# A change to a kernel

A Trainium2 kernel in raw Bass. Each change is traced through the code before it is run; then its result is given, and at the end why.

## The inputs

From the reference program:

~~~python
kernel_name = 'mk_macaron_d1_jaxref_r8_a2d548'
~~~

The reference program's inputs, by name, type and shape:

~~~text
L0_attn_x: float32 [16, 256, 128]
L0_attn_ln_w: float32 [128]
L0_attn_ln_b: float32 [128]
L0_attn_wq: float32 [16, 128, 8]
L0_attn_wk: float32 [16, 128, 8]
L0_attn_wv: float32 [16, 128, 8]
L0_attn_wo: float32 [128, 128]
L0_ffn_ln1_weight: float32 [128]
L0_ffn_ln1_bias: float32 [128]
L0_ffn_ln2_weight: float32 [128]
L0_ffn_ln2_bias: float32 [128]
L0_ffn_qkv_weight: float32 [256, 128]
L0_ffn_proj_weight: float32 [128, 128]
L0_ffn_router_weight: float32 [128, 8]
L0_ffn_moe_w1: float32 [8, 128, 512]
L0_ffn_moe_w2: float32 [8, 512, 128]
~~~

## The kernel

This version passes the check below. Parts that the changes do not touch are left out, as marked.

~~~python
from contextlib import ExitStack
import numpy as np
import concourse.bass as bass
from concourse import mybir
F32 = mybir.dt.float32
BF16 = mybir.dt.bfloat16
U32 = mybir.dt.uint32
I32 = mybir.dt.int32
ALU = mybir.AluOpType
ACT = mybir.ActivationFunctionType
AX = mybir.AxisListType
P = 128
EPS = 1e-5
HEADS, HD = 16, 8
SCALE = HD ** -0.5
NEG = -1e30
CREDIT = 32
def done(n):
    return n + (1 + CREDIT)
class Chain:
    def __init__(self, engine, sem):
        self.engine, self.sem, self.n = engine, sem, 0
    def __call__(self, ins):
        self.n += 1
        ins.then_inc(self.sem, 1)
        self.engine.wait_ge(self.sem, self.n)
def ahead_of(engine, count, ahead, rest):
    ahead(0, 0)
    with engine.Fori(0, count // 2 - 1) as i:
        for u in range(2):
            ahead(i * 2 + (u + 1), 1 - u)
            rest(i * 2 + u, u)
    ahead(count - 1, 1)
    rest(count - 2, 0)
    rest(count - 1, 1)
def bcast(ap, axis, n):
    wide = ap.unsqueeze(axis)
    shape = list(wide.shape)
    shape[axis] = n
    return wide.broadcast_to(shape)
def macaron_kernel(nc, x, at_ln_w, at_ln_b, wq, wk, wv, wo, ln1_w, ln1_b, ln2_w, ln2_b,
                   qkv_w, proj_w, router_w, moe_w1, moe_w2, out, stages=3):
    S, B, D = x.shape
    NT = S * B // P
    HALVES = B // P
    E, _, FF = moe_w1.shape
    FC = FF // P
    CAP = -(-S * B * 2 * 5 // (4 * E))
    CH = 2 * P
    NCH = CAP // CH
# ... lines 51 to 53 left out
    ROW = D + 4
    TOKEN, FIRST = D, D + 1
    N = S * B
    queues = [nc.dram_tensor(f"queue{i}", [E * CAP, ROW], F32).ap() for i in range(2)]
    answers = nc.dram_tensor("answers", [2 * N, D], F32).ap()
    q_parts = nc.dram_tensor("q_parts", [S, 3, D, B], BF16).ap()
    k_parts = nc.dram_tensor("k_parts", [S, 3, D, B], BF16).ap()
    zero_rows = nc.dram_tensor("zero_rows", [3, HEADS * B], BF16).ap()
    ctx = ExitStack()
    with ctx:
        def sb(name, shape, dt=F32):
            return ctx.enter_context(nc.sbuf_tensor(name, shape, dt))
        taken = []
        def sem(name):
            taken.append(nc.alloc_semaphore(name))
            return taken[-1]
        def recycle_semaphores():
            nc.clear_and_free_semaphores(taken)
            taken.clear()
            nc.all_engine_barrier()
        banks = [ctx.enter_context(nc.psum_tensor(f"bank{i}", [P, 512], F32)) for i in range(2)]
        st_ps = [ctx.enter_context(nc.psum_tensor(f"pair{i}", [P, 2, 512], F32)) for i in range(2)]
        banks += [ctx.enter_context(nc.psum_tensor(f"bank{i}", [P, 512], F32)) for i in (2, 3)]
        X = sb("X", [P, NT, D])
# ... lines 78 to 80 left out
        V = sb("V", [P, NT, D])
# ... lines 82 to 90 left out
        before = sb("before", [P, P])
# ... lines 92 to 106 left out
        filled = nc.alloc_semaphore("filled")
# ... lines 108 to 174 left out
            def _(pe):
                pe.wait_ge(loads, 16 * 14)
                pe.wait_ge(consts, 4)
                for i in range(2):
                    pe.transpose(banks[0][:, i * P:(i + 1) * P], qkv_in[i], ident[:, :])
                pe.transpose(banks[0][:, 2 * P:3 * P], proj_in, ident[:, :]).then_inc(wt_ps, 1)
# ... lines 181 to 195 left out
        def inverse_sqrt(chain, y, ve, t):
            dve = chain.engine
            chain(dve.tensor_scalar(y.bitcast(I32), ve.bitcast(I32), -0.5, float(0x5F3759DF), ALU.mult, ALU.add))
            for _ in range(3):
                chain(dve.scalar_tensor_tensor(t, y, -0.5, y, ALU.mult, ALU.mult))
                chain(dve.tensor_tensor(t, t, ve, ALU.mult))
                chain(dve.scalar_tensor_tensor(y, t, 1.5, y, ALU.add, ALU.mult))
        def norm_factors(chain, a, b, double):
            dve = chain.engine
            var, ve, t = (x_[:, a:b] for x_ in tiny[0:3])
            me, mo = stats[:, a:b, 1], stats[:, a:b, 4]
            chain(dve.tensor_tensor(t, me, mo, ALU.subtract))
            chain(dve.scalar_tensor_tensor(t, t, 0.25, t, ALU.mult, ALU.mult))
            chain(dve.tensor_tensor(var, stats[:, a:b, 2], stats[:, a:b, 5], ALU.add))
            chain(dve.scalar_tensor_tensor(var, var, 1.0 / D, t, ALU.mult, ALU.add))
            chain(dve.tensor_tensor(t, me, mo, ALU.add))
            chain(dve.tensor_scalar(mean[:, a:b], t, 0.5, None, ALU.mult))
            chain(dve.tensor_scalar(ve, var, EPS, None, ALU.add))
            inverse_sqrt(chain, r0[:, a:b], ve, t)
            if double:
                chain(dve.tensor_tensor(var, var, r0[:, a:b], ALU.mult))
                chain(dve.tensor_tensor(var, var, r0[:, a:b], ALU.mult))
                chain(dve.tensor_scalar(ve, var, EPS, None, ALU.add))
                inverse_sqrt(chain, r01[:, a:b], ve, t)
                chain(dve.tensor_tensor(r01[:, a:b], r01[:, a:b], r0[:, a:b], ALU.mult))
        def input_norm(dve, own):
            norm_factors(Chain(dve, own), 0, NT, True)
        sc = [sb(f"sc{i}", [P, HALVES, S, HEADS]) for i in range(4)]
        reduced = [sb(f"reduced{i}", [P, 512]) for i in range(2)]
        attnT = [sb(f"attnT{i}", [P, B]) for i in range(2)]
        mx = sb("mx", [P, HALVES, HEADS])
        den = sb("den", [P, HALVES, HEADS])
        logits = sb("logits", [P, NT, E])
        picks = [sb(f"pick{i}", [P, NT, E]) for i in range(2)]
        ranks = sb("ranks", [P, NT, E])
        tops = [sb(f"top{i}", [P, NT]) for i in range(2)]
        second = sb("second", [P, NT])
        gaps = sb("gaps", [P, NT])
        place = [sb(f"place{i}", [P, NT]) for i in range(2)]
        work = [sb(f"work{i}", [P, NT, E]) for i in range(2)]
        gate = [sb(f"gate{i}", [P, NT]) for i in range(2)]
        put_at = [sb(f"put_at{i}", [P, NT], U32) for i in range(2)]
        picked = sb("picked", [P, NT, E], BF16)
        picked_before = sb("picked_before", [P, E], BF16)
        answer_at = [sb(f"answer_at{i}", [P, 2], U32) for i in range(NCH)]
        choice = [sb(f"choice{i}", [P, 2]) for i in range(2)]
        w1s = [prodQ[0][:, 2 * i:2 * i + 2, :].rearrange("p a b -> p (a b)") for i in range(2)]
        w2s = [prodQ[0][:, 4 + 2 * i:6 + 2 * i, :].rearrange("p a (c f) -> p (a c) f", f=D) for i in range(2)]
        hidden = [prodQ[1][:, 4 * i:4 * i + 4, :] for i in range(2)]
        xe = [prodQ[1][:, 8 + 2 * i:10 + 2 * i, :].rearrange("p a b -> p (a b)")[:, 0:2 * ROW]
              .rearrange("p (a f) -> p a f", a=2) for i in range(2)]
        xeT = [prodQ[1][:, 12 + i, :] for i in range(2)]
        ye = [prodQ[1][:, 14 + i, :] for i in range(2)]
        def ffn_half(half, last):
            L = f"f{half}"
            def sm(name):
                return sem(f"{L}_{name}")
            queue = queues[half]
            G = NT // 4
            z_ready, zT_ps, zT_ready, qk_ps, q_copied, k_copied, v_ps, v_copied = credited = [
                sm(n) for n in ("z_ready", "zT_ps", "zT_ready", "qk_ps", "q_copied", "k_copied", "v_ps", "v_copied")]
            ln_own, coef = sm("ln_own"), sm("coef")
            shift = tiny[1]
            pz = [banks[0], banks[1]]
            pqk, pv = st_ps, [banks[2], banks[3]]
            with nc.Block() as block:
                @block.sync
                def _(sp):
                    for c in credited:
                        sp.sem_inc(c, CREDIT)
                @block.vector
                def _(dve):
                    def normalise(n, u):
                        dve.wait_ge(zT_ps, done(n - 2))
                        for k in range(4):
                            j = n * 4 + k
                            ins = dve.tensor_scalar(stageZ[u][:, k, :], X[:, bass.ds(j, 1), :],
                                                    mean[:, bass.ds(j, 1)], r01[:, bass.ds(j, 1)],
                                                    ALU.subtract, ALU.mult)
                        ins.then_inc(z_ready, 1)
                    def keep_k(n, u):
                        dve.wait_ge(qk_ps, done(n))
                        dve.tensor_copy(kT[:, bass.ds(n * 2, 2), :],
                                        pqk[u][:, 1, :].rearrange("p (s b) -> p s b", s=2)).then_inc(k_copied, 1)
                    input_norm(dve, ln_own)
                    dve.scalar_tensor_tensor(shift[:, :], mean[:, :], -1.0, r0[:, :], ALU.mult, ALU.mult)\
                       .then_inc(coef, 1)
                    ahead_of(dve, G, normalise, keep_k)
                @block.tensor
                def _(pe):
                    def turn(n, u):
                        pe.wait_ge(z_ready, done(n))
                        pe.wait_ge(zT_ready, done(n - 2))
                        for k in range(4):
                            ins = pe.transpose(pz[u][:, k * P:(k + 1) * P], stageZ[u][:, k, :], ident[:, :])
                        ins.then_inc(zT_ps, 1)
                    def project(n, u):
                        pe.wait_ge(zT_ready, done(n))
                        pe.wait_ge(q_copied, done(n - 2))
                        pe.wait_ge(k_copied, done(n - 2))
                        pe.matmul(pqk[u][:, 0, :], WqT[:, :], stageT[u][:, :], start=True, stop=True)
                        pe.matmul(pqk[u][:, 1, :], WkT[:, :], stageT[u][:, :], start=True, stop=True).then_inc(qk_ps, 1)
                        pe.wait_ge(v_copied, done(n - 2))
                        for k in range(4):
                            ins = pe.matmul(pv[u][:, k * P:(k + 1) * P], stageT[u][:, k * P:(k + 1) * P],
                                            WvT[:, :], start=True, stop=True)
                        ins.then_inc(v_ps, 1)
                    ahead_of(pe, G, turn, project)
                @block.scalar
                def _(act):
                    def scale(n, u):
                        act.wait_ge(zT_ps, done(n))
                        act.wait_ge(v_ps, done(n - 2))
                        act.activation(stageT[u][:, :], pz[u][:, :], ACT.Identity, bias=lnp[:, 1:2],
                                       scale=lnp[:, 0:1]).then_inc(zT_ready, 1)
                    def keep_qv(n, u):
                        act.wait_ge(qk_ps, done(n))
                        act.activation(qT[:, bass.ds(n * 2, 2), :],
                                       pqk[u][:, 0, :].rearrange("p (s b) -> p s b", s=2), ACT.Copy).then_inc(q_copied, 1)
                        act.wait_ge(v_ps, done(n))
                        act.activation(V[:, bass.ds(n * 4, 4), :],
                                       pv[u][:, :].rearrange("p (k f) -> p k f", k=4), ACT.Copy)\
                           .then_inc(v_copied, 1)
                        for k in range(4):
                            j = n * 4 + k
                            act.activation(H2[:, bass.ds(j, 1), :], X[:, bass.ds(j, 1), :], ACT.Identity,
                                           bias=shift[:, bass.ds(j, 1)], scale=r0[:, bass.ds(j, 1)])
                    act.wait_ge(coef, 1)
                    ahead_of(act, G, scale, keep_qv)
            groups = [(s, g) for s in range(S) for g in range(s // 8 + 1)]
            first = {s: groups.index((s, 0)) for s in range(S)}
            n_groups = {s: s // 8 + 1 for s in range(S)}
            def units(s, g):
                return min(4, s // 2 + 1 - 4 * g)
            prod_ready, red_ps, red_sb, tr_ps, sc_ready, centred, exped = (
                sm(n) for n in ("prod_ready", "red_ps", "red_sb", "tr_ps", "sc_ready", "centred", "exped"))
            probs_ready, pv_ready, pv_used, o_sb, y_ps, added, own = (
                sm(n) for n in ("probs_ready", "pv_ready", "pv_used", "o_sb", "y_ps", "added", "own"))
            pO, pY = st_ps[0][:, 0, :], st_ps[0][:, 1, :]
            BATCH = [(0, 8), (8, 16), (16, 24), (24, 28), (28, 32)]
            BATCHES = len(BATCH)
            ln2_own, queue_own, choice_own, placed = sm("ln2_own"), sm("queue_own"), sm("choice_own"), sm("placed")
            factors_ready = sm("factors_ready")
            z2_ready, z2T_ps, z2T_ready, lg_ps, lg_copied, picked_ready, ranks_ps, ranks_copied, \
                counted_before, scattered = (sm(n) for n in (
                    "z2_ready", "z2T_ps", "z2T_ready", "lg_ps", "lg_copied", "picked_ready", "ranks_ps",
                    "ranks_copied", "counted_before", "scattered"))
            pz2, plog = st_ps[1][:, 0, :], st_ps[1][:, 1, :]
            NORM = ROUTE = (9, 13, 17, 19, 21)
            RANK = (11, 15, 18, 20, 22)
            CHOOSE = (10, 14, 18, 20, 22)
            PLACE = (20, 22)
            LAGS = RANK[-1] + 1
            assert all(n == b // HALVES - 1 + 6 for n, (_, b) in zip(NORM, BATCH))
            def due(steps, i, do):
                if i in steps:
                    do(steps.index(i))
            POOLED = 3
            def normalised(engine, m):
                for j in range(*BATCH[m]):
                    ins = engine.tensor_scalar(Z2[:, j, 0:D], H2[:, j, :], mean[:, j:j + 1], r0[:, j:j + 1],
                                               ALU.subtract, ALU.mult)
                    if j % 4 == 3:
                        ins.then_inc(z2_ready, 1)
            def over_experts(chain, out_, values):
                engine = chain.engine
                if engine is nc.vector:
                    chain(engine.tensor_reduce(out_, values, AX.X, ALU.add))
                    return
                n = E // 2
                while n > 1:
                    chain(engine.tensor_tensor(values[:, :, 0:n], values[:, :, 0:n], values[:, :, n:2 * n], ALU.add))
                    n //= 2
                chain(engine.tensor_tensor(out_, values[:, :, 0], values[:, :, 1], ALU.add))
            def choose(chain, m):
                engine = chain.engine
                a, b = BATCH[m]
                engine.wait_ge(lg_copied, m + 1)
                lg, wk = logits[:, a:b, :], work[0][:, a:b, :]
                for k in range(2):
                    top, r = tops[k][:, a:b], Z2[:, a:b, FIRST] if k == 0 else second[:, a:b]
                    chain(engine.tensor_reduce(top, lg, AX.X, ALU.max))
                    chain(engine.tensor_tensor(wk, lg, bcast(top, 2, E), ALU.is_equal))
                    chain(engine.tensor_tensor(wk, wk, bcast(rank_of[:, :], 1, b - a), ALU.mult))
                    chain(engine.tensor_reduce(r, wk, AX.X, ALU.max))
                    chain(engine.tensor_tensor(picks[k][:, a:b, :], wk, bcast(r, 2, E), ALU.is_equal))
                    if k == 0:
                        chain(engine.tensor_scalar(wk, picks[0][:, a:b, :], NEG, None, ALU.mult))
                        chain(engine.tensor_tensor(lg, lg, wk, ALU.add))
                engine.tensor_tensor(picked[:, a:b, :], picks[0][:, a:b, :], picks[1][:, a:b, :], ALU.add)\
                    .then_inc(picked_ready, 1)
                engine.wait_ge(picked_ready, m + 1)
                chain(engine.tensor_tensor(gaps[:, a:b], tops[1][:, a:b], tops[0][:, a:b], ALU.subtract))
            def find_places(chain, m):
                engine = chain.engine
                a, b = BATCH[m]
                wk, spare, rk = work[0][:, a:b, :], work[1][:, a:b, :], ranks[:, a:b, :]
                engine.wait_ge(counted_before, m + 1)
                engine.wait_ge(ranks_copied, m + 1)
                chain(engine.tensor_scalar(spare, rk, float(CAP), 4.0 * E * CAP, ALU.is_ge, ALU.mult))
                chain(engine.tensor_tensor(wk, rk, spare, ALU.add))
                chain(engine.tensor_tensor(wk, wk, bcast(expert_base[:, :], 1, b - a), ALU.add))
                for k in range(2):
                    chain(engine.tensor_tensor(spare, picks[k][:, a:b, :], wk, ALU.mult))
                    over_experts(chain, place[k][:, a:b], spare)
                    chain(engine.tensor_copy(put_at[k][:, a:b], place[k][:, a:b]))
                engine.sem_inc(placed, 1)
                if m + 1 < BATCHES:
                    n = (b - a) // 2
                    chain(engine.tensor_tensor(spare[:, 0:n, :], picked[:, a:a + n, :], picked[:, a + n:b, :], ALU.add))
                    while n > 1:
                        n //= 2
                        chain(engine.tensor_tensor(spare[:, 0:n, :], spare[:, 0:n, :], spare[:, n:2 * n, :], ALU.add))
                    engine.tensor_tensor(picked_before[:, :], picked_before[:, :], spare[:, 0, :], ALU.add)\
                        .then_inc(counted_before, 1)
                    engine.wait_ge(counted_before, m + 2)
            with nc.Block() as block:
                @block.vector
                def _(dve):
                    chain = Chain(dve, own)
                    def qk_product(s):
                        n = 2 * (s // 2 + 1)
                        if s >= 2:
                            dve.wait_ge(red_ps, first[s - 2] + n_groups[s - 2])
                        dve.tensor_tensor(prodQ[s % 2][:, 0:n, :], bcast(qT[:, s, :], 1, n), kT[:, 0:n, :],
                                          ALU.mult).then_inc(prod_ready, 1)
                    def centre(s):
                        n = s + 1
                        dve.wait_ge(sc_ready, first[s] + n_groups[s])
                        chain(dve.tensor_reduce(mx[:, :, :], sc[s % 4][:, :, 0:n, :].rearrange("p a t h -> p a h t"),
                                                AX.X, ALU.max))
                        dve.tensor_tensor(sc[s % 4][:, :, 0:n, :], sc[s % 4][:, :, 0:n, :], bcast(mx[:, :, :], 2, n),
                                          ALU.subtract).then_inc(centred, 1)
                    def normalise(s):
                        n = s + 1
                        dve.wait_ge(exped, s + 1)
                        chain(dve.tensor_reduce(den[:, :, :], sc[s % 4][:, :, 0:n, :].rearrange("p a t h -> p a h t"),
                                                AX.X, ALU.add))
                        chain(dve.reciprocal(den[:, :, :], den[:, :, :]))
                        dve.tensor_tensor(sc[s % 4][:, :, 0:n, :], sc[s % 4][:, :, 0:n, :], bcast(den[:, :, :], 2, n),
                                          ALU.mult).then_inc(probs_ready, 1)
                    def pv_product(s, a):
                        n = s + 1
                        dve.wait_ge(probs_ready, s + 1)
                        if s:
                            dve.wait_ge(pv_used, 2 * s + a - 1)
                        dve.tensor_tensor(prodV[a][:, 0:n, :].rearrange("p t (h d) -> p t h d", d=HD),
                                          bcast(sc[s % 4][:, a, 0:n, :], 3, HD),
                                          V[:, a:a + 2 * s + 1:2, :].rearrange("p t (h d) -> p t h d", d=HD),
                                          ALU.mult).then_inc(pv_ready, 1)
                    def add(s):
                        dve.wait_ge(y_ps, s + 1)
                        h = H2[:, 2 * s:2 * s + 2, :]
                        dve.tensor_tensor(h, h, pY[:, 0:B].rearrange("p (a f) -> p a f", a=HALVES),
                                          ALU.add).then_inc(added, 1)
                    ln2_chain, queue_chain = Chain(dve, ln2_own), Chain(dve, choice_own)
                    def statistics(m):
                        a, b = BATCH[m]
                        dve.wait_ge(added, b // HALVES)
                        for j in range(a, b):
                            ins = dve.bn_stats(stats[:, j, :], H2[:, j, :])
                        ln2_chain(ins)
                    def factors(m):
                        norm_factors(ln2_chain, *BATCH[m], False)
                        dve.sem_inc(factors_ready, 1)
                        if m >= POOLED:
                            normalised(dve, m)
                    for i in range(LAGS):
                        if i < S:
                            qk_product(i)
                        due(NORM, i, statistics)
                        if 0 <= i - 3 < S:
                            pv_product(i - 3, 0)
                        due(NORM, i, factors)
                        if 0 <= i - 1 < S:
                            centre(i - 1)
                        if 0 <= i - 3 < S:
                            pv_product(i - 3, 1)
                        if 0 <= i - 2 < S:
                            normalise(i - 2)
                        if 0 <= i - 5 < S:
                            add(i - 5)
                        due(CHOOSE, i, lambda k: choose(queue_chain, k))
                        due(PLACE, i, lambda k: find_places(queue_chain, POOLED + k))
                @block.tensor
                def _(pe):
                    def reduce_heads(s):
                        pe.wait_ge(prod_ready, s + 1)
                        for g in range(n_groups[s]):
                            n = first[s] + g
                            if n >= 2:
                                pe.wait_ge(red_sb, n - 1)
                            for j in range(units(s, g)):
                                u = 4 * g + j
                                ins = pe.matmul(banks[n % 2][32 * j:32 * j + 32, :], select[:, :],
                                                prodQ[s % 2][:, 2 * u:2 * u + 2, :].rearrange("p t b -> p (t b)"),
                                                start=True, stop=True)
                            ins.then_inc(red_ps, 1)
                    def to_columns(s):
                        for g in range(n_groups[s]):
                            n = first[s] + g
                            m = 32 * units(s, g)
                            pe.wait_ge(red_sb, n + 1)
                            if n >= 2:
                                pe.wait_ge(sc_ready, n - 1)
                            for c in range(4):
                                ins = pe.transpose(banks[2 + n % 2][:, c * P:c * P + m],
                                                   reduced[n % 2][0:m, c * P:(c + 1) * P], ident[0:m, 0:m])
                            ins.then_inc(tr_ps, 1)
                    def sum_pv(s, a):
                        pe.wait_ge(pv_ready, 2 * s + a + 1)
                        if a == 0 and s:
                            pe.wait_ge(o_sb, s)
                        for t in range(s + 1):
                            ins = pe.matmul(pO[:, a * P:(a + 1) * P], prodV[a][:, t, :], ident[:, :],
                                            start=(t == 0), stop=(t == s))
                        ins.then_inc(pv_used, 1)
                    def project(s):
                        pe.wait_ge(o_sb, s + 1)
                        if s:
                            pe.wait_ge(added, s)
                        for a in range(HALVES):
                            ins = pe.matmul(pY[:, a * P:(a + 1) * P], attnT[s % 2][:, a * P:(a + 1) * P],
                                            WpT[:, :], start=True, stop=True)
                        ins.then_inc(y_ps, 1)
                    def route(m):
                        for g in range(BATCH[m][0] // 4, BATCH[m][1] // 4):
                            pe.wait_ge(z2_ready, g + 1)
                            if g:
                                pe.wait_ge(z2T_ready, g)
                            for k in range(4):
                                ins = pe.transpose(pz2[:, k * P:(k + 1) * P], Z2[:, 4 * g + k, 0:D], ident[:, :])
                            ins.then_inc(z2T_ps, 1)
                            pe.wait_ge(z2T_ready, g + 1)
                            at = 4 * g - BATCH[m][0]
                            if at == 0 and m:
                                pe.wait_ge(lg_copied, m)
                                pe.wait_ge(ranks_copied, m)
                            for k in range(4):
                                ins = pe.matmul(plog[:, (at + k) * E:(at + k + 1) * E], stageT[g % 2][:, k * P:(k + 1) * P],
                                                Wr[:, :], start=True, stop=True)
                            ins.then_inc(lg_ps, 1)
                    def rank(m):
                        pe.wait_ge(picked_ready, m + 1)
                        pe.wait_ge(counted_before, m + 1)
                        a, b = BATCH[m]
                        mine = picked[:, a:b, :].rearrange("p n e -> p (n e)")
                        out_ = plog[:, P:P + (b - a) * E]
                        pe.matmul(out_, beforeb[:, :], mine, start=True, stop=False, skip_group_check=True)
                        for d in range(1, b - a):
                            pe.matmul(out_[:, d * E:], onesb[:, :], mine[:, 0:(b - a - d) * E], start=False, stop=False,
                                      skip_group_check=True)
                        pe.matmul(out_, onesb[:, :], bcast(picked_before[:, :], 1, b - a), start=False, stop=True,
                                  skip_group_check=True).then_inc(ranks_ps, 1)
                    for i in range(LAGS):
                        if i < S:
                            reduce_heads(i)
                        if 0 <= i - 3 < S:
                            sum_pv(i - 3, 0)
                        if i < S:
                            to_columns(i)
                        due(RANK, i, rank)
                        if 0 <= i - 3 < S:
                            sum_pv(i - 3, 1)
                        due(ROUTE, i, route)
                        if 0 <= i - 4 < S:
                            project(i - 4)
                @block.gpsimd
                def _(pool):
                    chain = Chain(pool, queue_own)
                    pool.memset(picked_before[:, :], 0.0).then_inc(counted_before, 1)
                    pool.wait_ge(counted_before, 1)
                    for m in range(BATCHES):
                        if m < POOLED:
                            pool.wait_ge(factors_ready, m + 1)
                            normalised(pool, m)
                            find_places(chain, m)
                        else:
                            pool.wait_ge(placed, m + 1)
                        if m == 0:
                            pool.wait_ge(filled, 16 * 3)
                        for k in range(2):
                            for j in range(*BATCH[m]):
                                pool.indirect_dma_start(
                                    queue, bass.IndirectOffsetOnAxis(ap=put_at[k][:, j:j + 1], axis=0),
                                    Z2[:, j, :], None, bounds_check=E * CAP - 1, oob_is_err=False)\
                                    .then_inc(scattered, 16)
                    pool.wait_ge(scattered, 16 * 2 * NT)
                @block.scalar
                def _(act):
                    def scale_z2(m):
                        for g in range(BATCH[m][0] // 4, BATCH[m][1] // 4):
                            act.wait_ge(z2T_ps, g + 1)
                            if g >= 2:
                                act.wait_ge(lg_ps, g - 1)
                            act.activation(stageT[g % 2][:, :], pz2, ACT.Identity, bias=lnp[:, 3:4],
                                           scale=lnp[:, 2:3]).then_inc(z2T_ready, 1)
                    def keep_logits(m):
                        a, b = BATCH[m]
                        act.wait_ge(lg_ps, b // 4)
                        act.activation(logits[:, a:b, :], plog[:, 0:(b - a) * E].rearrange("p (k e) -> p k e", e=E),
                                       ACT.Copy).then_inc(lg_copied, 1)
                    def keep_ranks(m):
                        a, b = BATCH[m]
                        act.wait_ge(ranks_ps, m + 1)
                        act.activation(ranks[:, a:b, :], plog[:, P:P + (b - a) * E]
                                       .rearrange("p (n e) -> p n e", e=E), ACT.Copy).then_inc(ranks_copied, 1)
                    for i in range(LAGS):
                        if i < S:
                            for g in range(n_groups[i]):
                                n, m = first[i] + g, 32 * units(i, g)
                                act.wait_ge(red_ps, n + 1)
                                if n >= 2:
                                    act.wait_ge(tr_ps, n - 1)
                                act.activation(reduced[n % 2][0:m, :], banks[n % 2][0:m, :], ACT.Copy)\
                                   .then_inc(red_sb, 1)
                        if 0 <= i - 1 < S:
                            s = i - 1
                            act.wait_ge(centred, s + 1)
                            e = sc[s % 4][:, :, 0:s + 1, :]
                            act.activation(e, e, ACT.Exp, scale=SCALE).then_inc(exped, 1)
                        if i < S:
                            for g in range(n_groups[i]):
                                n, m = first[i] + g, units(i, g)
                                act.wait_ge(tr_ps, n + 1)
                                if i >= 4:
                                    act.wait_ge(pv_ready, 2 * (i - 3))
                                for par in range(2):
                                    src = banks[2 + n % 2][:, 2 * par * P:2 * (par + 1) * P]
                                    src = src.rearrange("p (a j h) -> p a j h", a=HALVES, h=32)[:, :, 0:m, 0:HEADS]
                                    t0 = 8 * g + par
                                    ins = act.activation(sc[i % 4][:, :, t0:t0 + 2 * m - 1:2, :], src, ACT.Copy)
                                ins.then_inc(sc_ready, 1)
                        due(ROUTE, i, scale_z2)
                        if 0 <= i - 3 < S:
                            s = i - 3
                            act.wait_ge(pv_used, 2 * s + 2)
                            if s >= 2:
                                act.wait_ge(y_ps, s - 1)
                            act.activation(attnT[s % 2][:, :], pO[:, 0:B], ACT.Copy).then_inc(o_sb, 1)
                        due(ROUTE, i, keep_logits)
                        due(RANK, i, keep_ranks)
            NPAIR, NC2 = E // 2, 2 * NCH
            w_in = [sm(f"w_in{u}") for u in range(2)]
            xe_in = [sm(f"xe_in{u}") for u in range(2)]
            ye_out = [sm(f"ye_out{u}") for u in range(2)]
            counted, choice_own, gap_exp, gate_own = sm("counted"), sm("at_own"), sm("gap_exp"), sm("gate_own")
            xeT_ps, xeT_ready, h_ps, h_ready, y2_ps, y2_copied, ye_free, at_ready = credited = [sm(n) for n in (
                "xeT_ps", "xeT_ready", "h_ps", "h_ready", "y2_ps", "y2_copied", "ye_free", "at_ready")]
            px, py = [banks[0], banks[1]], [banks[2], banks[3]]
            with nc.Block() as block:
                @block.sync
                def _(sp):
                    for c in credited:
                        sp.sem_inc(c, CREDIT)
                    with sp.Fori(0, NPAIR) as i:
                        for u in range(2):
                            sp.wait_ge(y2_ps, done(i * NC2 + (u * NCH - NCH - 1)))
                            sp.dma_start(w1s[u], moe_w1[bass.ds(i * 2 + u, 1), :, :].rearrange("e p f -> p (e f)"))\
                              .then_inc(w_in[u], 16)
                            sp.dma_start(w2s[u], moe_w2[bass.ds(i * 2 + u, 1), :, :]
                                         .rearrange("e (c p) f -> p (e c) f", p=P)).then_inc(w_in[u], 16)
                            for c in range(NCH):
                                n = i * NC2 + (u * NCH + c)
                                q = u * NCH + c
                                sp.wait_ge(xeT_ps, done(n - 2))
                                sp.wait_ge(at_ready, done(n - 2))
                                sp.dma_start(xe[q % 2], queue[bass.ds(n * CH, CH), :]
                                             .rearrange("(a p) f -> p a f", p=P)).then_inc(xe_in[q % 2], 16)
                @block.tensor
                def _(pe):
                    def turn(i, q):
                        i, q = i + q // NC2, q % NC2
                        n, b = i * NC2 + q, q % 2
                        pe.wait_ge(xe_in[b], i * (16 * NCH) + 16 * (q // 2 + 1))
                        pe.wait_ge(xeT_ready, done(n - 2))
                        for a in range(2):
                            ins = pe.transpose(px[b][:, a * P:(a + 1) * P], xe[b][:, a, 0:D], ident[:, :])
                        ins.then_inc(xeT_ps, 1)
                    def up(i, q):
                        i, q = i + q // NC2, q % NC2
                        n, b, u = i * NC2 + q, q % 2, q // NCH
                        pe.wait_ge(xeT_ready, done(n))
                        pe.wait_ge(h_ready, done(n - 2))
                        if q % NCH == 0:
                            pe.wait_ge(w_in[u], i * 32 + 32)
                        for f in range(FC):
                            ins = pe.matmul(st_ps[b][:, :, :].rearrange("p a c -> p (a c)")[:, f * CH:(f + 1) * CH],
                                            w1s[u][:, f * P:(f + 1) * P], xeT[b], start=True, stop=True)
                        ins.then_inc(h_ps, 1)
                    def down(i, q):
                        n, b, u = i * NC2 + q, q % 2, q // NCH
                        pe.wait_ge(h_ready, done(n))
                        pe.wait_ge(y2_copied, done(n - 2))
                        for a in range(2):
                            for f in range(FC):
                                ins = pe.matmul(py[b][:, a * P:(a + 1) * P],
                                                hidden[b][:, f, a * P:(a + 1) * P],
                                                w2s[u][:, f, :], start=(f == 0), stop=(f == FC - 1))
                        ins.then_inc(y2_ps, 1)
                    turn(0, 0)
                    up(0, 0)
                    turn(0, 1)
                    with pe.Fori(0, NPAIR - 1) as i:
                        for q in range(NC2):
                            up(i, q + 1)
                            turn(i, q + 2)
                            down(i, q)
                    for q in range(NC2):
                        if q + 1 < NC2:
                            up(NPAIR - 1, q + 1)
                        if q + 2 < NC2:
                            turn(NPAIR - 1, q + 2)
                        down(NPAIR - 1, q)
                @block.scalar
                def _(act):
                    act.activation(gaps[:, :], gaps[:, :], ACT.Exp).then_inc(gap_exp, 1)
                    with act.Fori(0, NPAIR) as i:
                        for q in range(NC2):
                            n = i * NC2 + q
                            act.wait_ge(h_ps, done(n))
                            act.wait_ge(y2_ps, done(n - 2))
                            act.activation(hidden[q % 2].rearrange("p a b -> p (a b)"),
                                           st_ps[q % 2][:, :, :].rearrange("p a c -> p (a c)"),
                                           ACT.Gelu).then_inc(h_ready, 1)
                @block.vector
                def _(dve):
                    def scale(i, q):
                        n, b = i * NC2 + q, q % 2
                        dve.wait_ge(xeT_ps, done(n))
                        dve.wait_ge(h_ps, done(n - 2))
                        dve.tensor_scalar(xeT[b], px[b][:, 0:CH], lnp[:, 2:3], lnp[:, 3:4],
                                          ALU.mult, ALU.add).then_inc(xeT_ready, 1)
                        i, q = i + q // NC2, q % NC2
                        dve.wait_ge(ye_free, done(n - NCH))
                        dve.tensor_scalar(choice[b][:, :], xe[b][:, :, FIRST],
                                          rank_of[:, bass.ds(i * 2 + q // NCH, 1)], float(N),
                                          ALU.not_equal, ALU.mult).then_inc(choice_own, 1)
                        dve.wait_ge(choice_own, n + 1)
                        dve.tensor_tensor(answer_at[q % NCH][:, :], choice[b][:, :], xe[b][:, :, TOKEN], ALU.add)\
                           .then_inc(at_ready, 1)
                    def keep(i, q):
                        n, b = i * NC2 + q, q % 2
                        dve.wait_ge(y2_ps, done(n))
                        dve.wait_ge(ye_free, done(n - 2))
                        dve.tensor_copy(ye[b], py[b][:, 0:CH]).then_inc(y2_copied, 1)
                    chain, t = Chain(dve, gate_own), tiny[0][:, :]
                    dve.wait_ge(gap_exp, 1)
                    chain(dve.tensor_scalar(t, gaps[:, :], 1.0, None, ALU.add))
                    chain(dve.reciprocal(gate[0][:, :], t))
                    chain(dve.tensor_tensor(gate[1][:, :], gate[0][:, :], gaps[:, :], ALU.mult))
                    for k in range(2):
                        chain(dve.scalar_tensor_tensor(gate[k][:, :], place[k][:, :], 2.0 * E * CAP, gate[k][:, :],
                                                       ALU.is_lt, ALU.mult))
                    scale(0, 0)
                    scale(0, 1)
                    with dve.Fori(0, NPAIR - 1) as i:
                        for q in range(NC2):
                            scale(i, q + 2)
                            keep(i, q)
                    for q in range(NC2):
                        if q + 2 < NC2:
                            scale(NPAIR - 1, q + 2)
                        keep(NPAIR - 1, q)
                @block.gpsimd
                def _(pool):
                    with pool.Fori(0, NPAIR) as i:
                        for q in range(NC2):
                            n = i * NC2 + q
                            pool.wait_ge(y2_copied, done(n))
                            pool.sem_inc(counted, 1)
                            for a in range(2):
                                pool.indirect_dma_start(
                                    answers, bass.IndirectOffsetOnAxis(ap=answer_at[q % NCH][:, a:a + 1], axis=0),
                                    ye[q % 2][:, a * D:(a + 1) * D], None, bounds_check=2 * N - 1, oob_is_err=False)\
                                    .then_inc(ye_out[q % 2], 16)
                            if q:
                                pool.wait_ge(ye_out[(q - 1) % 2], i * (32 * NCH) + 32 * ((q - 1) // 2 + 1))
                                pool.sem_inc(ye_free, 1)
                        pool.wait_ge(ye_out[(NC2 - 1) % 2], i * (32 * NCH) + 32 * NCH)
                        pool.sem_inc(ye_free, 1)
            PIECE = 4
            got = [sm(f"got{k}") for k in range(NT // PIECE)]
            mixed, own2, stored = sm("mixed"), sm("own2"), sm("stored")
            rows = [m[:, :, :].rearrange("p s (a f) -> p (s a) f", f=D) for m in (qT, kT)]
            by_choice = answers.rearrange("(k n p) f -> k p n f", k=2, p=P)
            with nc.Block() as block:
# ... lines 783 to 801 left out
                def _(act):
                    for j in range(0, NT, PIECE):
                        act.dma_start(rows[1][:, j:j + PIECE, :], by_choice[1][:, j:j + PIECE, :])\
                           .then_inc(got[j // PIECE], 16)
                @block.sync
                def _(sp):
                    for j in range(0, NT, PIECE):
                        sp.dma_start(rows[0][:, j:j + PIECE, :], by_choice[0][:, j:j + PIECE, :])\
                          .then_inc(got[j // PIECE], 16)
                    if last:
                        for g in range(NT // PIECE):
                            sp.wait_ge(mixed, g + 1)
                            sp.dma_start(outv[:, g * PIECE:(g + 1) * PIECE, :], X[:, g * PIECE:(g + 1) * PIECE, :])\
                              .then_inc(stored, 16)
                        sp.wait_ge(stored, 16 * (NT // PIECE))
        PART_Q, PART_K = (0, 0, 1, 1, 0, 2), (0, 1, 0, 1, 2, 0)
        MROW = 64
        KB = B // P
# ... lines 820 to 824 left out
        PT = [prodV[i // 2][:, :, :].rearrange(flat)[:, (i % 2) * 1024:(i % 2 + 1) * 1024]
# ... lines 826 to 839 left out
        def attention_half():
            def sm(name):
                return sem(f"at_{name}")
            grow, shift = tiny[0], tiny[1]
            class At:
                def __init__(self, i, c):
                    self.i, self.c = i, c
                    self.b, self.v, self.turn = i * 3 + c, c % 3, i + c // 3
                def next(self, k=1):
                    return At(self.i, self.c + k)
            PERB = 13 * 16
            cleared = sm("cleared")
            stack_in = [sm(f"stack_in{u}") for u in range(3)]
            def load(sp, at):
                for r in range(6):
                    for stack, src, p_ in ((qs, q_parts, PART_Q), (ks, k_parts, PART_K)):
                        sp.dma_start(stack[at.v][HD * r:HD * (r + 1), :, :],
                                     src[bass.ds(at.b, 1), p_[r], :, :]
                                     .rearrange("a (h d) t -> d (a h) t", d=HD)).then_inc(stack_in[at.v], 16)
                sp.dma_start(qs[at.v][MROW:MROW + 3, :, :].rearrange("p h t -> p (h t)"), zero_rows)\
                  .then_inc(stack_in[at.v], 16)
            G = NT // 4
# ... lines 862 to 899 left out
                    def normalise(n, u):
                        dve.wait_ge(zT_ps, done(n - 2))
                        for k in range(4):
                            j = n * 4 + k
                            ins = dve.tensor_scalar(stageZ[u][:, k, :], X[:, bass.ds(j, 1), :],
                                                    mean[:, bass.ds(j, 1)], r01[:, bass.ds(j, 1)],
                                                    ALU.subtract, ALU.mult)
                        ins.then_inc(z_ready, 1)
                    def leave_rest(n, u):
                        dve.wait_ge(hi_ready, done(n))
                        dve.wait_ge(lo_ready, done(n - 2))
                        for w in range(2):
                            ins = dve.tensor_tensor(rest[w][u], pqk[u][:, w, :], parts[w][u][:, 0, :], ALU.subtract)
                        ins.then_inc(rest_ready, 1)
# ... lines 914 to 941 left out
                    def turn(n, u):
                        pe.wait_ge(z_ready, done(n))
                        pe.wait_ge(zT_ready, done(n - 2))
                        for k in range(4):
                            ins = pe.transpose(pz[u][:, k * P:(k + 1) * P], stageZ[u][:, k, :], ident[:, :])
                        ins.then_inc(zT_ps, 1)
# ... lines 948 to 960 left out
                    def scale(n, u):
                        act.wait_ge(zT_ps, done(n))
                        act.wait_ge(v_ps, done(n - 2))
                        act.activation(stageT[u][:, :], pz[u][:, :], ACT.Identity, bias=lnp[:, 5:6],
                                       scale=lnp[:, 4:5]).then_inc(zT_ready, 1)
# ... lines 966 to 985 left out
            PAIRS = HEADS // 2
            LAG = 2
            def maxima_at(at, pr):
                of, h = (at.next(), HEADS // 2 + 2 * pr) if pr < PAIRS // 2 else (at.next(2), 2 * pr - HEADS // 2)
                return [(of, h), (of, h + 1)] if exists(of) else []
# ... lines 991 to 998 left out
            def use(b, k):
                if k == MAXIMA and isinstance(b, int) and b == 0:
                    return 1
                return b * 7 + (k - 3)
            def sum_use(b, g):
                return use(b, SUM0 + g) if g < 2 else use(b + 1, SUM2 + g - 2)
            def exists(at):
                return not isinstance(at.b, int) or at.b < S
            def all_sequences(engine, sequence):
                sequence(At(0, 0), True, False)
                with engine.Fori(0, (S - 4) // 3) as i:
                    for c in range(1, 4):
                        sequence(At(i, c), False, False)
                for b in range(S - 3, S):
                    sequence(At(0, b), False, b == S - 1)
# ... lines 1014 to 1018 left out
                    def send_maxima(at):
                        sp.wait_ge(mp_ready, done(at.b))
                        for c in range(3):
                            sp.dma_start(qs[at.v][MROW + c:MROW + c + 1, :, :], m_parts[:, c:c + 1, :])\
                              .then_inc(m_in[at.v], 16)
                    def sequence(at, first, last):
                        if exists(at.next(2)):
                            sp.wait_ge(st_done, done(at.b * PAIRS - 1))
                            load(sp, at.next(2))
                        if not last:
                            send_maxima(at.next())
# ... lines 1030 to 1033 left out
                    def wait_count(s_, value):
                        pool.wait_ge(s_, value)
                        pool.sem_inc(counted, 1)
                    def spread_v(at):
                        wait_count(pv_done, done((at.b - 2) * PAIRS - 1))
                        for a in range(KB):
                            ins = pool.tensor_copy(Vp[at.v][:, a, :, 0:HD],
                                                   V[:, bass.ds(at.b * KB + a, 1), :]
                                                   .rearrange("p a (h d) -> p (a h) d", d=HD))
                        ins.then_inc(vp_ready, 1)
                    def sequence(at, first, last):
                        for pr in range(PAIRS):
                            wait_count(exp_done, done(at.b * PAIRS + pr))
                            diag = PT[pr % 4].rearrange("p j (c s) -> p (j c) s", s=P)[:, 0:8:2, :]
                            pool.affine_select(out=diag, in_=diag, compare_op=ALU.is_ge, fill=0.0, base=0,
                                               pattern=[[0, 4], [1, P]], channel_multiplier=-1)\
                                .then_inc(masked, 1)
                            if pr == 3 and not last:
                                spread_v(at.next())
# ... lines 1053 to 1069 left out
                    def maxima_rows(b, n):
                        pe.wait_ge(m_ready, done(b))
                        pe.wait_ge(shared_free, done(n - 1))
                        for a in range(KB):
                            ins = pe.transpose(shared[0:HEADS, a * P:(a + 1) * P], negm[:, a, :], ident[:, :])
                        ins.then_inc(shared_ps, 1)
# ... lines 1076 to 1100 left out
                    def sums_to_tokens(at, g, skipped=0):
                        pe.wait_ge(sums_copied, done(at.b * 4 + g))
                        pe.wait_ge(shared_free, done(sum_use(at.b, g) - 1 - skipped))
                        for a in range(KB):
                            ins = pe.transpose(shared[:, a * P:(a + 1) * P], sums[g % 2][:, a * P:(a + 1) * P],
                                               ident[:, :])
                        ins.then_inc(shared_ps, 1)
                    def turn_heads(at, skipped=0):
                        pe.wait_ge(heads_done, done(at.b * 4 + 3))
                        pe.wait_ge(shared_free, done(use(at.b + 1, TURN) - 1 - skipped))
                        for a in range(KB):
                            ins = pe.transpose(shared[:, a * P:(a + 1) * P], heads_out[at.v][:, a, :], ident[:, :])
                        ins.then_inc(shared_ps, 1)
                    def project(at, skipped=0):
                        pe.wait_ge(outT_ready, done(at.b))
                        pe.wait_ge(shared_free, done(use(at.b + 1, OUT) - 1 - skipped))
                        for a in range(KB):
                            ins = pe.matmul(shared[:, a * P:(a + 1) * P], heads_outT[:, a * P:(a + 1) * P],
                                            Woa[:, :], start=True, stop=True)
                        ins.then_inc(shared_ps, 1)
# ... lines 1121 to 1163 left out
                    def copy_sums(at, g, skipped=0):
                        act.wait_ge(pv_done, done(at.b * PAIRS + (2 * g + 1)))
                        act.wait_ge(shared_ps, done(sum_use(at.b, g - 2) - skipped if g >= 2
                                                 else sum_use(at.b - 1, g + 2)))
                        act.activation(sums[g % 2], pv_bank[:, 0:B], ACT.Copy).then_inc(sums_copied, 1)
                    def copy_heads(at, skipped=0):
                        act.wait_ge(shared_ps, done(use(at.b + 1, TURN) - skipped))
                        act.activation(heads_outT, shared[:, 0:B], ACT.Copy).then_inc(shared_free, 1)
                        act.wait_ge(shared_free, done(use(at.b + 1, TURN) - skipped))
                        act.sem_inc(outT_ready, 1)
# ... lines 1174 to 1191 left out
                    def maxima(b, h):
                        n = b * HEADS + h
                        if h == 0:
                            dve.wait_ge(m_ready, done(b - 1))
                        dve.wait_ge(s_ps, done(n))
                        dve.tensor_reduce(mx3[:, h, :], s_bank[h % 2][:, 0:3 * P].rearrange("p (c t) -> p c t", c=3),
                                          AX.X, ALU.max, negate=True).then_inc(s_max, 1)
                    def combine(b):
                        dve.wait_ge(s_max, done(b * HEADS + (HEADS - 1)))
                        dve.tensor_copy(negm[:, 0, :], mx3[:, :, 0])
                        dve.tensor_tensor(negm[:, 1, :], mx3[:, :, 1], mx3[:, :, 2], ALU.min).then_inc(m_ready, 1)
# ... lines 1203 to 1227 left out
                    def add(at, skipped=0):
                        dve.wait_ge(shared_ps, done(use(at.b + 1, OUT) - skipped))
                        xb = X[:, bass.ds(at.b * KB, KB), :]
                        dve.tensor_tensor(xb, xb, shared[:, 0:B].rearrange("p (a f) -> p a f", a=KB), ALU.add)\
                           .then_inc(shared_free, 1)
                        dve.wait_ge(shared_free, done(use(at.b + 1, OUT) - skipped))
                        for a in range(KB):
                            dve.bn_stats(stats[:, bass.ds(at.b * KB + a, 1), :], X[:, bass.ds(at.b * KB + a, 1), :])
# ... lines 1236 to 1273 left out
                    def _(sp):
                        sp.dma_start(outv, X[:, :, :]).then_inc(stored, 16)
                        sp.wait_ge(stored, 16)
# ... lines 1277 to 1283 left out
_INS = ["L0_attn_x", "L0_attn_ln_w", "L0_attn_ln_b", "L0_attn_wq", "L0_attn_wk", "L0_attn_wv", "L0_attn_wo",
        "L0_ffn_ln1_weight", "L0_ffn_ln1_bias", "L0_ffn_ln2_weight", "L0_ffn_ln2_bias", "L0_ffn_qkv_weight",
        "L0_ffn_proj_weight", "L0_ffn_router_weight", "L0_ffn_moe_w1", "L0_ffn_moe_w2"]
_OUTS = [((16, 256, 128), "float32")]
def kernel(**inputs):
# ... lines 1289 to 1294 left out
    for name in _INS:
        a = _np.ascontiguousarray(inputs[name])
        arrays[f"in_{name}_dram"] = a
        args.append(nc.dram_tensor(f"in_{name}_dram", a.shape, _mybir.dt.from_np(a.dtype), kind="ExternalInput").ap())
    for i, (shape, dtype) in enumerate(_OUTS):
        dt = _mybir.dt.from_np(_np.dtype(dtype))
        args.append(nc.dram_tensor(f"out_{i}_dram", shape, dt, kind="ExternalOutput").ap())
# ... lines 1302 to 1306 left out
~~~

## The check

Each version is built for the chip and then run in the instruction-level simulator with its race detector on. The run must end, and the outputs must be finite and agree with the reference within bounds. A version can fail by a data race, a semaphore race, a deadlock, NaN or inf, wrong values, a read of memory that it has not written, or a refusal by the build. The simulator fills memory that was never written with NaN and refuses most reads of bytes that still belong to an earlier tile.

## Change 1, to the kernel above

~~~diff
--- before.py
+++ after.py
@@ -342,7 +342,7 @@
                     "ranks_copied", "counted_before", "scattered"))
             pz2, plog = st_ps[1][:, 0, :], st_ps[1][:, 1, :]
             NORM = ROUTE = (9, 13, 17, 19, 21)
-            RANK = (11, 15, 18, 20, 22)
+            RANK = (11, 15, 19, 20, 22)
             CHOOSE = (10, 14, 18, 20, 22)
             PLACE = (20, 22)
             LAGS = RANK[-1] + 1
@@ -633,8 +633,8 @@
                             if s >= 2:
                                 act.wait_ge(y_ps, s - 1)
                             act.activation(attnT[s % 2][:, :], pO[:, 0:B], ACT.Copy).then_inc(o_sb, 1)
+                        due(RANK, i, keep_ranks)
                         due(ROUTE, i, keep_logits)
-                        due(RANK, i, keep_ranks)
             NPAIR, NC2 = E // 2, 2 * NCH
             w_in = [sm(f"w_in{u}") for u in range(2)]
             xe_in = [sm(f"xe_in{u}") for u in range(2)]
~~~

### Trace

1. Hunks in order.
 - Hunk 1: `RANK = (11, 15, 19, 20, 22)` moves batch 2's `rank(2)` (PE) and `keep_ranks(2)` (ACT) from i=18 to i=19. This touches `plog` = `st_ps[1][:, 1, :]`, `ranks`, `ranks_ps`, `ranks_copied`. `LAGS` stays 23.
 - Hunk 2: on ACT, `due(RANK, i, keep_ranks)` now comes before `due(ROUTE, i, keep_logits)`. No operand changes.

2. Where does the swap act? ROUTE is (9, 13, 17, 19, 21) and RANK is (11, 15, 19, 20, 22). They meet only at i=19, with ROUTE index 3 and RANK index 2. Elsewhere one of the two calls does nothing, so ACT's order changes only there.

3. PE at i=19. S is 16, so `reduce_heads`, `to_columns` and `sum_pv` are past their ranges. The order is `rank(2)`, `route(3)`, `project(15)`. `rank(2)` waits `picked_ready` 3 and `counted_before` 3. The former comes from DVE `choose(2)` at i=18, which waits `lg_copied` 3; ACT gives that at i=17 in `keep_logits(2)`. The latter comes from Pool `find_places(1)`, which needs `ranks_copied` 2, given at i=15. Neither depends on i=19, so `rank(2)` finishes and `ranks_ps` becomes 3.

4. Does `route(3)` form a cycle with ACT? Batch 3 is (24, 28), so g=6 only.
 - PE waits `z2_ready` 7 and `z2T_ready` 6, transposes into `pz2`, raises `z2T_ps` to 7, and waits `z2T_ready` 7.
 - ACT `scale_z2(3)` waits `z2T_ps` 7 and `lg_ps` 5, writes `stageT[0]`, and raises `z2T_ready` to 7.
 - PE then waits `lg_copied` 3 and `ranks_copied` 3 before its logits matmuls.
 - ACT skips `attnT` (i-3=16), then runs `keep_ranks(2)`: `act.wait_ge(ranks_ps, m + 1)` needs 3, already due from step 3. It raises `ranks_copied` to 3.
 - PE proceeds, and `lg_ps` becomes 7. ACT `keep_logits(3)` waits `lg_ps` b//4 = 7 and raises `lg_copied` to 4.
 With the old ACT order, `keep_logits(3)` would wait for 7 while PE waited for `ranks_copied` 3. The swap breaks that cycle. The single group matters: the ranks wait comes after the only `z2T_ready` this batch needs.

5. Does `z2_ready` 7 arrive? DVE i=19 runs `statistics(3)`, waiting `added` 14. `add(13)` runs at i=18, fed by `project(13)` at PE i=17. `factors(3)` then calls `normalised(dve, 3)`. No i=19 DVE line waits for ranks. Batches 0 to 2 already gave six increments, since `choose(2)` needed logits of all of them. Closed.

6. Does delayed `project(15)` strand anything? It waits `o_sb` 16 (ACT i=18) and `added` 15 (DVE i=19, `add(14)`, fed by `project(14)` at PE i=18). DVE `add(15)` waits `y_ps` 16 at i=20, after every DVE line that `route(3)` needs. Closed.

7. Pool and the following trips. `find_places(2)` waits `counted_before` 3 and `ranks_copied` 3, then gives `counted_before` 4. At i=20 DVE runs `choose(3)` (`lg_copied` 4, `picked_ready` 4) before `find_places(3)`. PE `rank(3)` waits `picked_ready` 4 and `counted_before` 4, and ACT `keep_ranks(3)` gives `ranks_copied` 4, which frees `find_places(3)`. At i=21 `route(4)` finds `lg_copied` 4 and `ranks_copied` 4. At i=22 `rank(4)` gets `counted_before` 5 from `find_places(3)`. All waits are met.

8. Can PE and ACT meet in the `plog` bank? The Trainium skill's page on PSUM says two engines in one bank and quadrant collide even at disjoint columns, so the whole bank counts.
 - `rank(2)` writes after `keep_logits(2)`, through `lg_copied` 3, `choose(2)` and `picked_ready` 3; `keep_ranks(1)` was awaited by `route(2)`.
 - `keep_ranks(2)` reads while PE may be in `route(3)`, but `pe.wait_ge(ranks_copied, m)` with m=3 holds the logits writes back. The transposes go to `pz2`, the other 2 KiB bank of the pair.
 - `keep_logits(3)` ends before `rank(3)` through `lg_copied` 4, `choose(3)`, `picked_ready` 4.

9. Does a start flag in the bank spoil ranks? `rank(2)`'s accumulation is complete on PE before `route(3)` issues its `start=True` logits; the bits it clears belong to a finished group, and the data are kept. Values stand.

10. SBUF under the new overlap. Pool's late `find_places(2)` uses columns 16:24 of `work`, `picks`, `picked`, while DVE's batch 3 uses 24:28. `picked_before` is overwritten by Pool only after `ranks_copied` 3, after `rank(2)` read it; DVE's later write waits `counted_before` 4. Each count retains its increments, so no semaphore meaning changes.

11. Forecast: a pass. The riskiest access is `keep_ranks(2)` beside `route(3)` in one bank, closed by `pe.wait_ge(ranks_copied, m)`; the possible cycle is closed by the swapped ACT lines. Left-out lines do not bear on this phase's order.

Verdict before the run: it passes the check (chance of passing: 95 in 100).

### Result

The version passed the check.

## Why change 1 passed

A near version deadlocked:

~~~text
DeadlockException: Deadlock detected!
simulate(): machine quiescent with 48 timeline(s) still parked — deadlock:
  core 0 I-1328: parked on SemWait { wait: SyncWait { sync_type: semaphore, id: 131, ant_name: Some("f0_y_ps"), wait_mode: sem_ge_imm, wait_value: Some(16), wait_reg: None }, receive_overhead_ns: 7 }
  core 0 I-2223: parked on SemWait { wait: SyncWait { sync_type: semaphore, id: 146, ant_name: Some("f0_ranks_copied"), wait_mode: sem_ge_imm, wait_value: Some(3), wait_reg: None }, receive_overhead_ns: 29 }
[cut]
~~~

From that version to this one:

~~~diff
--- before.py
+++ after.py
@@ -634,6 +634,6 @@
                                 act.wait_ge(y_ps, s - 1)
                             act.activation(attnT[s % 2][:, :], pO[:, 0:B], ACT.Copy).then_inc(o_sb, 1)
+                        due(RANK, i, keep_ranks)
                         due(ROUTE, i, keep_logits)
-                        due(RANK, i, keep_ranks)
             NPAIR, NC2 = E // 2, 2 * NCH
             w_in = [sm(f"w_in{u}") for u in range(2)]
~~~

The sensitive place is iteration 19, the only one where ROUTE (9, 13, 17, 19, 21) and the new RANK (11, 15, 19, 20, 22) meet. PE issues `rank(2)`, `route(3)`, `project(15)`.

Before its logits matmuls `route(3)` executes `pe.wait_ge(ranks_copied, m)`, so it needs `ranks_copied` 3. ACT supplies that in `keep_ranks(2)`, which waits only `ranks_ps` 3, already raised by `rank(2)`. ACT's `keep_logits(3)` waits `lg_ps` 7, which `route(3)` raises only after that wait. With `due(RANK, i, keep_ranks)` ahead of `due(ROUTE, i, keep_logits)`, ACT runs them in the order PE needs. `scale_z2(3)` comes earlier still and batch 3 has one group, so no later `z2T_ready` is due.

The near version differs only in the order of these two calls. There ACT waits for `lg_ps` 7 while PE waits for `ranks_copied` 3: a cycle. The message shows a wait for `f0_ranks_copied` 3, likely in `route(3)`, though Pool's `find_places(2)` waits for the same value. It also shows `f0_y_ps` 16, likely DVE's `add(15)`, since `project(15)` stands behind `route(3)` on PE. The message does not name the pair.

The deciding rule comes from the code: each engine's in-order waits must form no cycle.

On a chip. No chip run of this version is shown, and a pass in the simulator leaves that open.

The trace in hindsight. The forecast was right. Step 4 decided it: it ran `route(3)` against `scale_z2(3)`, `keep_ranks(2)` and `keep_logits(3)`, and named the very cycle that the near version ran into. Step 6 placed `project(15)` behind `route(3)` and `add(15)` on `y_ps` 16, which agrees with the other printed wait. The recount agrees: batch 3 is group 6, `lg_ps` 7, `z2_ready` 7, `lg_copied` 3 before and 4 after, `counted_before` 4 from `find_places(2)`. The pass settles, for the simulator, the doubts of steps 8 to 10 about the shared bank, the start flag and `picked_before`. No step rested on left-out lines.

To carry over. When a step of a hand-scheduled pipeline is moved into the iteration of another step that shares its buffer, check that every engine runs the two steps in the same order, and follow each wait to its increment across the engines for that iteration.
